# A change to a kernel

A Trainium2 kernel in raw Bass. Each change is traced through the code before it is run; then its result is given, and at the end why.

## The inputs

From the reference program:

~~~python
kernel_name = 'mk_macaron_d1_jaxref_r4_484ca6'
~~~

The reference program's inputs, by name, type and shape:

~~~text
L0_attn_x: float32 [32, 512, 256]
L0_attn_Wq: float32 [256, 256]
L0_attn_Wk: float32 [256, 256]
L0_attn_Wv: float32 [256, 256]
L0_attn_Wf: float32 [256, 256]
L0_attn_g_norm_w: float32 [64]
L0_attn_Wo: float32 [256, 256]
L0_ffn_m1: float32 [256, 64]
L0_ffn_m2: float32 [64, 16, 64]
L0_ffn_mb: float32 [16, 64]
L0_ffn_w1: float32 [256, 16, 64]
L0_ffn_w2: float32 [64, 16, 256]
L0_ffn_b2: float32 [256]
~~~

## The kernel

This version passes the check below. Parts that the changes do not touch are left out, as marked.

~~~python
from contextlib import ExitStack
import concourse.bass as bass
from concourse import mybir
P = 128
class Tile:
    def __init__(self, n0, base, tiles, i=None, unroll=2):
        self.n = n0 if i is None else i * unroll + n0
        self.row = self.n - base
        self.slot = n0 % 2
        self.half = n0 // 2 if i is None else i * (unroll // 2) + n0 // 2
        self.ring = n0 % 4
        self.chunk = (n0 - base) % 4
        self.quarter = n0 // 4 if i is None else i * (unroll // 4) + n0 // 4
        self.seq = (n0 - base) // 4 if i is None else i * (unroll // 4) + (n0 - base) // 4
        self.last = base + tiles
    def has(self, lag):
        return not isinstance(self.n, int) or 0 <= self.n - lag < self.last
def after(eng, sem, tile, lag=0):
    if tile.has(lag):
        eng.wait_ge(sem, tile.n + (1 - lag))
def after_dma(eng, sems, tile, lag=0):
    if tile.has(lag):
        eng.wait_ge(sems[tile.slot], tile.half * 16 + 16 * (1 - lag // 2))
def after_ring_dma(eng, sems, tile, lag=0):
    if tile.has(lag):
        back, ring = divmod(tile.ring - lag, 4)
        eng.wait_ge(sems[ring], tile.quarter * 16 + 16 * (1 + back))
class Phase:
    def __init__(self, stages, tiles, base, unroll, longest_lag, starts_at, opening=None, closing=None):
        self.stages = [(*entry, 0)[:3] for entry in stages]
        self.tiles, self.base, self.unroll, self.starts_at = tiles, base, unroll, starts_at
        self.opening, self.closing = opening, closing
        low = min(o for _, o, _ in self.stages)
        high = max(o for _, o, _ in self.stages)
        self.first, self.end = -high, tiles - low
        self.loop_from = -(-(longest_lag - low) // unroll) * unroll
        self.trips = (tiles - high - self.loop_from) // unroll
        self.loop_to = self.loop_from + self.trips * unroll
    def step(self, s, i=None):
        if s == self.first and self.opening:
            self.opening()
        for stage, offset, extra in self.stages:
            if i is not None or 0 <= s + offset < self.tiles + extra:
                stage(Tile(self.base + s + offset, self.base, self.tiles, i, self.unroll))
        if s == self.end - 1 and self.closing:
            self.closing()
def flow(eng, *phases):
    draining = []
    for phase in phases:
        filling = [(phase.starts_at + s, 1, phase, s) for s in range(phase.first, phase.loop_from)]
        for _, _, which, s in sorted(draining + filling, key=lambda e: e[:2]):
# ... lines 52 to 56 left out
    for _, _, which, s in draining:
        which.step(s)
def build(nc, a, out, tiles, d_model, d_ff, d2, d_low, heads):
    f32, f16, bf16 = mybir.dt.float32, mybir.dt.float16, mybir.dt.bfloat16
# ... lines 61 to 75 left out
    HD = d_model // heads
    PAIRS = d_model // P
# ... lines 78 to 82 left out
    with ctx:
        def sb(name, shape, dt=f32):
            return ctx.enter_context(nc.sbuf_tensor(name, shape, dt))
        def sem(name):
            return ctx.enter_context(nc.semaphore(name))
        def pair(name):
            return [sem(f"{name}0"), sem(f"{name}1")]
        def four(name):
            return [sem(f"{name}{r}") for r in range(4)]
        banks = ctx.enter_context(nc.psum_tensor("banks", [P, 8 * BANK], f32))
        def bank(first, count=1):
# ... lines 94 to 112 left out
        x_in = sb("x_in", [P, 2, d_model])
        x_res = sb("x_res", [P, 2, d_model])
        x_out = sb("x_out", [P, 2, d_model])
        step = sb("step", [P, GROUPS, d2 + 2], bf16)
        low_h1 = sb("low_h1", [P, 2, P], f16)
        low_hl = sb("low_hl", [P, 2, P], f16)
# ... lines 119 to 125 stand in the diff
        gates_out = sb("gates_out", [P, 2, 2, d_model])
        att_x_res = sb("att_x_res", [P, 2, d_model])
        att_x_out = sb("att_x_out", [P, 2, d_model])
        names = ["w1", "w2", "m1", "m2", "mb"]
        loaded = {n: sem(f"loaded_{n}") for n in names + ["b2", "wqkfv", "wo", "g"]}
        mb_rows_placed = sem("mb_rows_placed")
        ident_zeroed, ident_made = sem("ident_zeroed"), sem("ident_made")
        far_zeroed = sem("far_zeroed")
        consts_set, norm_consts_set = sem("consts_set"), sem("norm_consts_set")
        highs_made, lows_made = sem("highs_made"), sem("lows_made")
        mb_chain = sem("mb_chain")
        MASKS = 5 + P // HD
        masks_zeroed, masks_made, wo_scaled = sem("masks_zeroed"), sem("masks_made"), sem("wo_scaled")
        class Norm:
            def __init__(self, tag, x):
# ... lines 141 to 149 left out
                self.stats_made, self.moments_made = sem(f"{tag}_stats_made"), sem(f"{tag}_moments_made")
                self.var_eps_made, self.rstd_made = sem(f"{tag}_var_eps_made"), sem(f"{tag}_rstd_made")
                self.centred, self.normed = sem(f"{tag}_centred"), sem(f"{tag}_normed")
                self.turned = sem(f"{tag}_turned")
                self.high_made, self.low_made = sem(f"{tag}_xT_high_made"), sem(f"{tag}_xT_low_made")
            def load(self, sp, t, src_t):
                after(sp, self.centred, t, lag=2)
                sp.dma_start(self.x[:, t.slot], src_t[t.row]).then_inc(self.loaded[t.slot], 16)
# ... lines 158 to 169 left out
            def centre(self, pool, t):
                after(pool, self.moments_made, t)
                nc.gpsimd.tensor_tensor(self.var_eps[:, t.slot], self.moments[:, t.slot, 1:2], eps_col[:, 0:1],
                                        ALU.add).then_inc(self.var_eps_made, 1)
                after(pool, self.var_eps_made, t)
                nc.gpsimd.tensor_tensor(self.rstd[:, t.slot], self.var_eps[:, t.slot], minus_half[:, 0:1],
                                        ALU.pow).then_inc(self.rstd_made, 1)
                nc.gpsimd.tensor_tensor(self.xc[:, t.slot], self.x[:, t.slot],
                                        self.moments[:, t.slot, 0:1].broadcast_to([P, d_model]), ALU.subtract
                                        ).then_inc(self.centred, 1)
                after(pool, self.rstd_made, t)
                after(pool, self.centred, t)
                after(pool, self.turned, t, lag=2)
                nc.gpsimd.tensor_tensor(self.xn[:, t.slot], self.xc[:, t.slot],
                                        self.rstd[:, t.slot].broadcast_to([P, d_model]), ALU.mult
                                        ).then_inc(self.normed, 1)
            def turn(self, pe, t, xT_ps):
                after(pe, self.normed, t)
                after(pe, self.low_made, t, lag=1)
                for k in range(KD):
                    last = nc.tensor.transpose(xT_ps[:, k * P:(k + 1) * P], self.xn[:, t.slot, k * P:(k + 1) * P],
                                               ident32[:, :])
                last.then_inc(self.turned, 1)
# ... lines 193 to 197 left out
            def low(self, dve, t, xT_ps):
                after(dve, self.high_made, t)
                nc.vector.tensor_tensor(self.xT_hl[:, t.ring, 1], xT_ps.rearrange("p (k t) -> p k t", k=KD),
                                        self.xT_hl[:, t.ring, 0], ALU.subtract).then_inc(self.low_made, 1)
        norm = Norm("ffn", x_in)
        norm2 = Norm("att", x_out)
        with ExitStack() as staging:
# ... lines 205 to 248 left out
            def make_ffn_consts(pool):
# ... lines 250 to 261 left out
                nc.gpsimd.memset(eps_sum_col[:, :], EPS * HD).then_inc(norm_consts_set, 1)
# ... lines 263 to 266 left out
            def make_attention_consts(pool):
# ... lines 268 to 279 left out
                nc.gpsimd.tensor_tensor(tri_f[:, :], causal[:, :], half_f[:, :],
                                        ALU.subtract).then_inc(masks_made, 1)
# ... lines 282 to 289 left out
            def round_low_rank(act):
                nc.scalar.preload_act_table_set("natural_log_exp_and_others")
                act.wait_ge(loaded["m1"], 32)
                nc.scalar.activation(m1_hl[:, 0], m1_f[:, :, :], ACT.Copy, scale=S_LOW).then_inc(highs_made, 1)
                act.wait_ge(loaded["m2"], 32)
                nc.scalar.activation(m2_high2[:, :], m2_f[:, :], ACT.Copy, scale=S_LOW).then_inc(highs_made, 1)
            def round_up(act):
                act.wait_ge(loaded["w1"], 16)
                nc.scalar.activation(w1_hl[:, 0], w1_f[:, :, :], ACT.Copy, scale=S_UP).then_inc(highs_made, 1)
            def round_down(act):
                act.wait_ge(loaded["w2"], 32)
                nc.scalar.activation(w2_hl[:, 0], w2_f[:, :, :], ACT.Copy, scale=S_DOWN).then_inc(highs_made, 1)
                act.wait_ge(loaded["b2"], 16)
                nc.scalar.activation(half_b2[:, :], b2_f[:, :], ACT.Copy, scale=0.5).then_inc(highs_made, 1)
            def round_attention(act):
                act.wait_ge(loaded["wqkfv"], 64)
                nc.scalar.activation(wqkfv_hl[:, 0], wqkfv_f[:, :, :, :].rearrange("p k n d -> p k (n d)"),
                                     ACT.Copy, scale=S_ATT).then_inc(highs_made, 1)
                act.wait_ge(wo_scaled, 1)
                nc.scalar.activation(wo_hl[:, 0], wo_f[:, :, :], ACT.Copy, scale=S_ATT).then_inc(highs_made, 1)
# ... lines 310 to 313 left out
            def rest_of_low_rank_in(dve):
                dve.wait_ge(highs_made, 1)
                nc.vector.scalar_tensor_tensor(m1_hl[:, 1], m1_f[:, :, :], S_LOW, m1_hl[:, 0],
                                               ALU.mult, ALU.subtract).then_inc(lows_made, 1)
            def first_parts_of_bias(dve):
# ... lines 319 to 321 left out
                nc.vector.scalar_tensor_tensor(mb_rest[:, 0], mb_f[:, :], S_LOW, mb_parts[:, 0],
                                               ALU.mult, ALU.subtract).then_inc(mb_chain, 1)
# ... lines 324 to 334 left out
            def rest_of_up(dve):
                dve.wait_ge(highs_made, 3)
                nc.vector.scalar_tensor_tensor(w1_hl[:, 1], w1_f[:, :, :], S_UP, w1_hl[:, 0],
                                               ALU.mult, ALU.subtract).then_inc(lows_made, 1)
            def rest_of_down(dve):
                dve.wait_ge(highs_made, 4)
                nc.vector.scalar_tensor_tensor(w2_hl[:, 1], w2_f[:, :, :], S_DOWN, w2_hl[:, 0],
                                               ALU.mult, ALU.subtract).then_inc(lows_made, 1)
# ... lines 343 to 347 left out
            def rest_of_attention(dve):
                dve.wait_ge(highs_made, 6)
                nc.vector.scalar_tensor_tensor(wqkfv_hl[:, 1],
                                               wqkfv_f[:, :, :, :].rearrange("p k n d -> p k (n d)"), S_ATT,
                                               wqkfv_hl[:, 0], ALU.mult, ALU.subtract).then_inc(lows_made, 1)
                dve.wait_ge(highs_made, 7)
                nc.vector.scalar_tensor_tensor(wo_hl[:, 1], wo_f[:, :, :], S_ATT, wo_hl[:, 0],
                                               ALU.mult, ALU.subtract).then_inc(lows_made, 1)
        def three(dst, left, right, blocks):
            last = None
            for k in range(blocks):
                for lp, rp in ((0, 0), (0, 1), (1, 0)):
                    last = nc.tensor.matmul(dst, left(lp, k), right(rp, k), start=(k == 0 and lp == rp),
# ... lines 361 to 367 left out
        def ffn_phase(src, dst, base, starts_at, low_ps, res_ps, xT_ps, x1T_ps=None, projected=None):
# ... lines 369 to 371 left out
            D = d_model
# ... lines 373 to 376 left out
            def is_first(t):
                return isinstance(t.n, int) and t.row == 0
            def on_sync(sp):
                def load_residual(t):
                    after(sp, out_made, t, lag=2)
                    sp.dma_start(x_res[:, t.slot], src_t[t.row]).then_inc(res_loaded[t.slot], 16)
                def store(t):
# ... lines 384 to 392 stand in the diff
                def begin():
                    if in_first:
                        load_low_rank_in(sp)
# ... lines 396 to 398 left out
                def finish_stores():
                    for s in range(2):
                        if in_first:
                            sp.wait_ge(qkvf_stored[s], 16 * tiles // 2)
                            sp.wait_ge(gates_stored[s], 16 * tiles // 2)
                        sp.wait_ge(out_stored[s], 16 * (base + tiles) // 2)
                if in_first:
# ... lines 406 to 412 stand in the diff
                return Phase(stages, tiles, base, UNROLL, LONGEST_LAG, starts_at, begin, finish_stores)
            def on_gpsimd(pool):
                def add_bias(t):
# ... lines 416 to 420 left out
                stages = [(add_bias, -1), (lambda t: norm.centre(pool, t), 4)]
                def gate_low(t):
                    after(pool, S["gate_high"], t)
# ... lines 424 to 431 stand in the diff
                return Phase(stages, tiles, base, UNROLL, LONGEST_LAG, starts_at)
            def on_scalar(act):
                def mid_high(t):
# ... lines 435 to 438 left out
                def low_high(t):
                    after(act, low_done, t)
                    after(act, logits_done, t, lag=2)
                    nc.scalar.activation(low_hl[:, t.slot], low_ps, ACT.Copy).then_inc(low_high_made, 1)
                    nc.scalar.activation(low_h1[0:d_low, t.slot], low_ps[0:d_low, :],
                                         ACT.Copy).then_inc(low_h1_made, 1)
                def swish(t):
                    nc.scalar.preload_act_table_set("silu_and_others")
                    after(act, qk_projected, t)
# ... lines 448 to 456 stand in the diff
                                         ).then_inc(S["gate_exp"], 1)
                    after(act, S["gate_exp"], t)
                    after(act, S["gate_logsig"], t, lag=2)
                    nc.scalar.activation(lnone[:, t.slot], absgate[:, t.slot], ACT.Ln, bias=1.0
                                         ).then_inc(S["gate_ln"], 1)
                def gate_high(t):
                    after(act, S["gate_logsig"], t)
                    after_dma(act, gates_stored, t, lag=2)
                    nc.scalar.activation(gates_out[:, t.slot, 1], logsig[:, t.slot], ACT.Exp, scale=GATE)
                    nc.scalar.activation(halves_of(gates_out[:, t.slot])[:, 0], logsig[:, t.slot], ACT.Copy
                                         ).then_inc(S["gate_high"], 1)
                def scale_vf(t):
# ... lines 469 to 481 stand in the diff
                return Phase([(low_high, 2), high, (mid_high, 0)], tiles, base, UNROLL, LONGEST_LAG, starts_at)
            def on_vector(dve):
                groups = runmax[:, :].rearrange("p (g d) -> p g d", g=GROUPS)
# ... lines 485 to 503 left out
                def mid_low(t):
                    after(dve, mid_high_made, t)
                    nc.vector.scalar_tensor_tensor(midT_hl[:, t.slot, 1], mid_ps[t.slot], 0.0,
                                                   midT_hl[:, t.slot, 0], ALU.max,
                                                   ALU.subtract).then_inc(mid_low_made, 1)
                def low_low(t):
                    after(dve, low_high_made, t)
                    nc.vector.tensor_tensor(low_hl[d_low:P, t.slot], low_ps[d_low:P, :],
                                            low_hl[d_low:P, t.slot], ALU.subtract).then_inc(low_low_made, 1)
# ... lines 513 to 521 left out
                def low_of_x1(t):
                    after(dve, norm.stats_made, t, lag=-7)
                    after(dve, norm2.stats_made, t, lag=-1)
                    norm2.low(dve, t, x1T_ps)
# ... lines 526 to 532 stand in the diff
                              (lambda t: norm2.stats(dve, t, out_made), -2), (low_of_x1, -3),
                              (lambda t: norm.aggregate(dve, t), 4), (lambda t: norm2.aggregate(dve, t), -2),
                              (first_only(rest_of_low_rank_in, dve), 4), (first_only(first_parts_of_bias, dve), 4),
                              (lambda t: norm.low(dve, t, xT_ps), 3), (first_only(rest_of_low_rank_out, dve), 3),
# ... lines 537 to 541 left out
                stages = [(finish, -2), (lambda t: norm.stats(dve, t), 4), (low_low, 2), (first_max, 1),
# ... lines 543 to 545 left out
            def on_tensor(pe):
# ... lines 547 to 558 left out
                def turn_x1(t):
                    after(pe, runmax_made, t, lag=-3)
                    norm2.turn(pe, t, x1T_ps)
                def mask_logits(t):
                    if is_first(t) and in_first:
                        pe.wait_ge(highs_made, 2)
                        pe.wait_ge(lows_made, 2)
                        pe.wait_ge(mb_rows_placed, 16)
# ... lines 567 to 572 stand in the diff
                    after(pe, runmax_made, t, lag=1)
                    if in_first:
                        after(pe, norm.low_made, t, lag=-2)
                        after(pe, norm2.low_made, t, lag=4)
                    for c in range(2):
                        cols = slice(c * BANK, (c + 1) * BANK)
                        nc.tensor.matmul(logits_ps[:, cols], low_hl[:, t.slot], m2_high2[:, cols],
                                         start=True, stop=False)
                        last = nc.tensor.matmul(logits_ps[:, cols], low_h1[:, t.slot], m2_low_mb[:, cols],
                                                start=False, stop=True)
                    last.then_inc(logits_done, 1)
                def up(t):
# ... lines 585 to 589 left out
                    elif isinstance(t.n, int) and t.row == 1 and not in_first:
                        pe.wait_ge(S["logit_made"], tiles)
                        pe.wait_ge(S["decay_col_made"], tiles // CHUNKS * (CHUNKS - 1))
# ... lines 593 to 603 left out
                def pick(t):
# ... lines 605 to 607 left out
                    for c in range(KF):
                        cols = slice(c * P, (c + 1) * P)
                        last = nc.tensor.matmul(mid_ps[t.slot][:, cols], unpicked[:, t.slot, cols],
                                                far_ident[:, :], start=False, stop=True,
                                                skip_group_check=True)
                    last.then_inc(mid_picked, 1)
# ... lines 614 to 639 left out
                def project_qk(t):
# ... lines 641 to 646 left out
                    three(qkvf_ps[:, D:2 * D], lambda p, k: x1T[:, t.ring, p, k],
                          lambda p, k: wqkfv_hl[:, p, k, D:2 * D], KD).then_inc(qk_projected, 1)
                def project_vf(t):
# ... lines 650 to 654 left out
                    three(qkvf_ps[:, :], lambda p, k: norm2.xT_hl[:, t.ring, p, k],
                          lambda p, k: wqkfv_hl[:, p, k, 2 * D:4 * D], KD).then_inc(vf_projected, 1)
                if in_first:
                    stages = [(turn_x, 3), (turn_x1, -3), (up, 0), (pick, 0), (project_vf, -5), (low_rank, 2), (mask_logits, 1),
                              (project_qk, -5), (down, -1)]
                else:
                    stages = [(mask_logits, 1), (low_rank, 2), (up, 0), (pick, 0), (turn_x, 3), (down, -1)]
                return Phase(stages, tiles, base, UNROLL, LONGEST_LAG, starts_at)
            return on_sync, on_gpsimd, on_scalar, on_vector, on_tensor
        def attention_phase(src, projected, dst, starts_at):
# ... lines 665 to 667 left out
            D = d_model
            fb = sb
            bank_G, bank_T, bank_state, bank_pair = bank(0), bank(1), bank(2), bank(3, 2)
            bank_logits, bank_PtT, bank_o = bank(5), bank(6), bank(7)
            L_ps, col_ps = bank_logits[:, 0:D], bank_logits[:, D:D + PAIRS]
            o_ps, out_ps = bank_o[:, 0:D], bank_o[:, D:2 * D]
# ... lines 674 to 680 stand in the diff
            expnG = fb("expnG", [P, 2, D])
            decay_rows = fb("decay_rows", [P, 4, D])
# ... lines 683 to 689 stand in the diff
            minus_top = fb("minus_top", [P, 2, heads])
            prob = fb("prob", [P, 2, D])
            total = fb("total", [P, 2, heads])
            inv_total = fb("inv_total", [P, 2, heads])
            Pt = fb("Pt", [P, 2, D])
            state = fb("state", [P, 2, 2, PAIRS, P])
            state_sum = fb("state_sum", [P, 2, PAIRS, P])
# ... lines 697 to 708 left out
            def pairs_of(ap):
                return ap.rearrange("p (a c) -> p a c", a=PAIRS)
# ... lines 711 to 714 left out
            def after_chunk(eng, sem, t, counted, lag=0):
                chunk = (t.chunk - lag) % CHUNKS
                if chunk in counted and t.has(lag):
                    seq = t.seq + (t.chunk - lag) // CHUNKS
                    eng.wait_ge(sem, seq * len(counted) + chunk - counted[0] + 1)
            def after_last_chunk(eng, sem, t, counted, lag):
                if (t.chunk - lag) % CHUNKS not in counted:
                    lag += 1
                after_chunk(eng, sem, t, counted, lag)
            def on_sync(sp):
                def load_gates(t):
                    after(sp, S["St_made"], t, lag=4)
                    sp.dma_start(gates[:, t.ring], gates_by_tile[t.row]).then_inc(gates_loaded[t.ring], 16)
                def load_mixed(t):
                    if t.chunk:
                        after_chunk(sp, S["decay_col_done"], t, LATER, lag=4)
                        sp.dma_start(mixed[:, t.ring], mixed_rows[t.row - 1, :, 0:1]
                                     ).then_inc(mixed_loaded[t.ring], 16)
                def load_qkv(t):
                    after(sp, S["o_done"], t, lag=4)
                    sp.dma_start(qkv[:, t.ring], projected[t.row]).then_inc(qkv_loaded[t.ring], 16)
                def load_residual(t):
                    after(sp, S["att_res_added"], t, lag=2)
                    sp.dma_start(x_res[:, t.slot], src_t[t.row]).then_inc(res_loaded[t.slot], 16)
                def store(t):
                    after(sp, S["att_res_added"], t)
                    sp.dma_start(dst_t[t.row], x_out[:, t.slot]).then_inc(att_stored[t.slot], 16)
                def begin():
                    for s in range(2):
                        sp.wait_ge(qkvf_stored[s], 16 * 16)
# ... lines 745 to 782 left out
            def on_scalar(act):
                def exp_sums(t):
# ... lines 785 to 789 left out
                    nc.scalar.activation(expG[:, t.ring], G_ps, ACT.Exp).then_inc(S["expG_made"], 1)
                    if t.chunk:
                        after_chunk(act, S["decay_own_made"], t, LATER, lag=4)
                        nc.scalar.activation(decay_rows[:, t.ring], decay_ps, ACT.Exp
                                             ).then_inc(S["decay_rows_made"], 1)
                        after_chunk(act, S["decay_col_done"], t, LATER)
                        after_chunk(act, S["Hv_made"], t, LATER, lag=4)
                        nc.scalar.activation(decay_col[:, t.ring], col_ps, ACT.Exp
                                             ).then_inc(S["decay_col_made"], 1)
# ... lines 799 to 807 stand in the diff
                    after(act, S["inv_total_made"], t, lag=2)
                    for h in range(heads):
                        cols = slice(h * HD, (h + 1) * HD)
                        last = nc.scalar.activation(prob[:, t.slot, cols], logit[:, t.slot, cols], ACT.Exp,
                                                    bias=minus_top[:, t.slot, h:h + 1],
                                                    accum_out=total[:, t.slot, h:h + 1])
                    last.then_inc(S["prob_made"], 1)
                def evacuate_PtT(t):
                    after(act, S["PtT_done"], t)
                    after(act, S["o_done"], t, lag=2)
                    nc.scalar.activation(PtT[:, t.slot], pairs_of(PtT_ps), ACT.Copy).then_inc(S["PtT_made"], 1)
# ... lines 819 to 831 left out
            def on_vector(dve):
                def make_St(t):
# ... lines 834 to 836 left out
                    nc.vector.scalar_tensor_tensor(St[:, t.ring], gates[:, t.ring, 1], 1.0, expnG[:, t.slot],
                                                   ALU.subtract, ALU.mult, reverse0=True
                                                   ).then_inc(S["St_made"], 1)
                def mask_AB(t):
# ... lines 841 to 843 left out
                    which = slice(0 if has_A else 1, 2 if has_B else 1)
                    count = which.stop - which.start
                    after(dve, S["A_done"], t)
                    after(dve, S["B_done"], t, lag=2)
                    after(dve, S["L_done"], t, lag=2)
                    after(dve, S["o_done"], t, lag=4)
                    nc.vector.tensor_tensor(
                        masked[:, t.slot, :, which].rearrange("p z b (a t) -> p z (b a) t", a=PAIRS),
                        pair_ps[:, :, which].rearrange("p z b (a t) -> p z (b a) t", a=PAIRS),
# ... lines 853 to 858 stand in the diff
                    after(dve, S["prob_made"], t, lag=2)
                    nc.vector.scalar_tensor_tensor(logit[:, t.slot], L_ps, QK_SCALE,
                                                   expG[:, t.ring], ALU.mult, ALU.mult
# ... lines 862 to 889 left out
                def decay_Hv(t):
                    if t.chunk:
# ... lines 892 to 894 left out
                        for a in range(PAIRS):
                            last = nc.vector.scalar_tensor_tensor(
                                state[:, t.slot, 1, a], state_sum[:, 1, a], decay_col[:, t.ring, a:a + 1],
                                own_head[:, :], ALU.mult, ALU.mult)
                        last.then_inc(S["Hv_made"], 1)
                def divide_o(t):
# ... lines 901 to 906 left out
                def sum_squares(t):
# ... lines 908 to 910 left out
                def o_low(t):
                    after(dve, S["o_high_made"], t)
                    nc.vector.tensor_tensor(oT[:, t.slot, 1], pairs_of(oT_ps), oT[:, t.slot, 0],
                                            ALU.subtract).then_inc(S["o_low_made"], 1)
                def finish(t):
                    after(dve, S["proj_done"], t)
                    after_dma(dve, res_loaded, t)
                    after_dma(dve, att_stored, t, lag=2)
# ... lines 919 to 925 stand in the diff
            def on_tensor(pe):
                def is_first(t):
                    return isinstance(t.n, int) and t.n == 0
                def transpose_kSt(t):
                    if is_first(t):
                        pe.wait_ge(runmax_made, tiles)
                        pe.wait_ge(norm.low_made, tiles)
# ... lines 933 to 963 stand in the diff
                        if t.chunk:
                            nc.tensor.matmul(dst[:, a * P:(a + 1) * P], left[:, a],
                                             state[:, t.slot, which, a], start=True, stop=True)
                        for z in range(2):
                            at = a * P + z * HD
                            last = nc.tensor.matmul(dst[:, at:at + HD], inner[:, z, a * P:(a + 1) * P],
                                                    right[:, at:at + HD], start=(t.chunk == 0),
                                                    stop=True,
                                                    skip_group_check=True)
                    last.then_inc(done, 1)
# ... lines 974 to 979 left out
                def read_out(t):
                    if is_first(t):
                        pe.wait_ge(swish_made, tiles)
# ... lines 983 to 987 left out
                def update_states(t):
                    if t.chunk < CHUNKS - 1:
                        if is_first(t):
                            pe.wait_ge(norm2.low_made, tiles)
                        after_last_chunk(pe, S["state_sum_made"], t, EARLIER, lag=1)
                        k, v = qkv[:, t.ring, 1], qkv[:, t.ring, 2]
                        for n, (left, right) in enumerate(((k, St[:, t.ring]), (St[:, t.ring], v))):
                            for a in range(PAIRS):
                                cols = slice(a * P, (a + 1) * P)
                                at = (n * PAIRS + a) * P
                                last = nc.tensor.matmul(bank_state[:, at:at + P], left[:, cols], right[:, cols],
                                                        start=True, stop=True)
                        last.then_inc(S["update_done"], 1)
                def log_gate_sums(t):
# ... lines 1002 to 1008 left out
                    for part in range(2):
                        last = nc.tensor.matmul(G_ps, ramp16[:, :], now[:, part],
                                                start=(part == 0), stop=(part == 1))
                    if t.chunk:
                        after_ring_dma(pe, mixed_loaded, t)
                        between = halves_of(mixed[:, t.ring])
                        for part in range(2):
                            last = nc.tensor.matmul(decay_ps, ones16[:, :], between[:, part],
                                                    start=(part == 0), stop=(part == 1))
                    last.then_inc(S["G_done"], 1)
                    if t.chunk:
                        after(pe, S["logit_made"], t, lag=2)
                        after_last_chunk(pe, S["decay_col_made"], t, LATER, lag=1)
                        for a in range(PAIRS):
                            for part in range(2):
                                last = nc.tensor.matmul(col_ps[:, a:a + 1],
                                                        between[:, part, a * P:(a + 1) * P], ones16[:, 0:1],
                                                        start=(part == 0), stop=(part == 1))
                        last.then_inc(S["decay_col_done"], 1)
# ... lines 1028 to 1036 left out
                def transpose_o(t):
# ... lines 1038 to 1040 left out
                    for a in range(PAIRS):
                        last = nc.tensor.transpose(oT_ps[:, a * P:(a + 1) * P], o_norm[:, t.slot, a * P:(a + 1) * P],
                                                   ident32[:, :])
                    last.then_inc(S["o_turned"], 1)
                def transpose_Pt(t):
# ... lines 1046 to 1048 left out
                    for a in range(PAIRS):
                        last = nc.tensor.transpose(PtT_ps[:, a * P:(a + 1) * P], Pt[:, t.slot, a * P:(a + 1) * P],
                                                   ident32[:, :])
                    last.then_inc(S["PtT_done"], 1)
                return Phase([(transpose_kSt, 1), (logits, 0), (products_A, 1),
# ... lines 1054 to 1056 left out
            return on_sync, on_gpsimd, on_scalar, on_vector, on_tensor
        res_loaded, out_stored, att_stored = pair("res_loaded"), pair("out_stored"), pair("att_stored")
        qk_projected, vf_projected = sem("qk_projected"), sem("vf_projected")
# ... lines 1060 to 1071 stand in the diff
            "o_done", "o_raw_made", "o_sq_made", "o_sum_made", "o_sum_eps_made", "o_rms_made",
            "o_norm_made", "o_turned", "o_high_made", "o_low_made",
            "proj_done", "att_res_added")}
        low_done, low_high_made = sem("low_done"), sem("low_high_made")
        low_h1_made, low_low_made = sem("low_h1_made"), sem("low_low_made")
        logits_done, runmax_made, step_made = sem("logits_done"), sem("runmax_made"), sem("step_made")
        unpicked_made, mid_picked = sem("unpicked_made"), sem("mid_picked")
        mid_high_made, mid_low_made = sem("mid_high_made"), sem("mid_low_made")
# ... lines 1080 to 1086 stand in the diff
        SECOND_AT = ATTENTION_AT + tiles + 3
        sync_1, gpsimd_1, scalar_1, vector_1, tensor_1 = ffn_phase(
            a["x"], x1, 0, 0, bank(0)[:, d_model:d_model + P], bank(0)[:, 0:d_model],
            bank(1)[:, 0:d_model], bank(2)[:, 0:d_model], projected)
        sync_2, gpsimd_2, scalar_2, vector_2, tensor_2 = attention_phase(x1, projected, x2, ATTENTION_AT)
        sync_3, gpsimd_3, scalar_3, vector_3, tensor_3 = ffn_phase(
            x2, out, tiles, SECOND_AT, bank(0)[:, 0:P], bank(7)[:, 0:d_model], bank(0)[:, d_model:2 * d_model])
# ... lines 1094 to 1114 left out
def kernel(**inputs):
# ... lines 1116 to 1128 left out
    tokens, d_model = arrays["in_L0_attn_x"].shape
# ... lines 1130 to 1135 left out
~~~

## The check

Each version is built for the chip and then run in the instruction-level simulator with its race detector on. The run must end, and the outputs must be finite and agree with the reference within bounds. A version can fail by a data race, a semaphore race, a deadlock, NaN or inf, wrong values, a read of memory that it has not written, or a refusal by the build. The simulator fills memory that was never written with NaN and refuses most reads of bytes that still belong to an earlier tile.

## Change 1, to the kernel above

~~~diff
--- before.py
+++ after.py
@@ -119,7 +119,7 @@
         runmax = sb("runmax", [P, d_ff])
         unpicked = sb("unpicked", [P, 2, d_ff], bf16)
         midT_hl = sb("midT_hl", [P, 2, 2, KF, P], f16)
-        qkvf_out = sb("qkvf_out", [P, 2, 4, d_model])
+        qkvf_out = sb("qkvf_out", [P, 2, 5, d_model])
         absgate = sb("absgate", [P, 2, d_model])
         lnone = sb("lnone", [P, 2, d_model])
         logsig = sb("logsig", [P, 2, d_model])
@@ -384,9 +384,8 @@
                     after(sp, out_made, t)
                     sp.dma_start(dst_t[t.row], x_out[:, t.slot]).then_inc(out_stored[t.slot], 16)
                 def store_projected(t):
-                    after(sp, vf_scaled, t)
-                    after(sp, swish_made, t)
-                    sp.dma_start(projected[t.row], qkvf_out[:, t.slot, 0:3]).then_inc(qkvf_stored[t.slot], 16)
+                    after(sp, q_low_made, t)
+                    sp.dma_start(projected[t.row], qkvf_out[:, t.slot, 0:4]).then_inc(qkvf_stored[t.slot], 16)
                 def store_gates(t):
                     after(sp, S["gate_low"], t)
                     sp.dma_start(gates_by_tile[t.row], gates_out[:, t.slot]).then_inc(gates_stored[t.slot], 16)
@@ -406,7 +405,7 @@
                     stages = [(lambda t: norm.load(sp, t, src_t), 5), (first_only(load_up, sp), 5),
                               (load_residual, 0), (store, -2),
                               (first_only(load_down, sp), 3), (first_only(load_attention, sp), 2),
-                              (store_projected, -6),
+                              (store_projected, -7),
                               (store_gates, -8)]
                 else:
                     stages = [(lambda t: norm.load(sp, t, src_t), 5), (load_residual, 0), (store, -2)]
@@ -424,8 +423,13 @@
                     high_low = halves_of(gates_out[:, t.slot])
                     nc.gpsimd.tensor_tensor(high_low[:, 1], logsig[:, t.slot], high_low[:, 0], ALU.subtract
                                             ).then_inc(S["gate_low"], 1)
+                def q_low(t):
+                    after(pool, q_high_made, t)
+                    q_hl = halves_of(qkvf_out[:, t.slot, 3:4])
+                    nc.gpsimd.tensor_tensor(q_hl[:, 1], qkvf_out[:, t.slot, 0], q_hl[:, 0], ALU.subtract
+                                            ).then_inc(q_low_made, 1)
                 if in_first:
-                    stages += [(lambda t: norm2.centre(pool, t), -2), (gate_low, -7),
+                    stages += [(lambda t: norm2.centre(pool, t), -2), (q_low, -6), (gate_low, -7),
                                (first_only(make_attention_consts, pool), 0)]
                     return Phase(stages, tiles, base, UNROLL, LONGEST_LAG, starts_at,
                                  lambda: make_ffn_consts(pool))
@@ -448,9 +452,13 @@
                     nc.scalar.activation(qkvf_out[:, t.slot, 0:2], qkvf_ps[:, :].rearrange("p (n d) -> p n d", n=2),
                                          ACT.Silu, scale=1.0 / S_ATT).then_inc(swish_made, 1)
                     nc.scalar.preload_act_table_set("natural_log_exp_and_others")
+                def q_high(t):
+                    after(act, swish_made, t)
+                    nc.scalar.activation(halves_of(qkvf_out[:, t.slot, 3:4])[:, 0], qkvf_out[:, t.slot, 0], ACT.Copy
+                                         ).then_inc(q_high_made, 1)
                 def gate_softplus(t):
                     after(act, vf_scaled, t)
-                    nc.scalar.activation(absgate[:, t.slot], qkvf_out[:, t.slot, 3], ACT.Abs
+                    nc.scalar.activation(absgate[:, t.slot], qkvf_out[:, t.slot, 4], ACT.Abs
                                          ).then_inc(S["gate_abs"], 1)
                     after(act, S["gate_abs"], t)
                     nc.scalar.activation(absgate[:, t.slot], absgate[:, t.slot], ACT.Exp, scale=-1.0
@@ -469,13 +477,13 @@
                     after(act, vf_projected, t)
                     after_dma(act, qkvf_stored, t, lag=2)
                     after(act, S["gate_logsig"], t, lag=2)
-                    nc.scalar.activation(qkvf_out[:, t.slot, 2:4], qkvf_ps[:, :].rearrange("p (n d) -> p n d", n=2),
+                    nc.scalar.activation(qkvf_out[:, t.slot, 2:5:2], qkvf_ps[:, :].rearrange("p (n d) -> p n d", n=2),
                                          ACT.Copy, scale=1.0 / S_ATT).then_inc(vf_scaled, 1)
                 high = (lambda t: norm.high(act, t, xT_ps, mid_picked), 3)
                 if in_first:
                     stages = [high, (first_only(round_up, act), 3), (lambda t: norm2.high(act, t, x1T_ps, qk_projected), -3),
                               (mid_high, 0), (scale_vf, -5), (low_high, 2), (first_only(round_down, act), 2),
-                              (swish, -5), (gate_softplus, -5), (gate_high, -6),
+                              (swish, -5), (q_high, -5), (gate_softplus, -5), (gate_high, -6),
                               (first_only(round_attention, act), -1)]
                     return Phase(stages, tiles, base, UNROLL, LONGEST_LAG, starts_at,
                                  lambda: round_low_rank(act))
@@ -526,7 +534,7 @@
                 def gate_logsig(t):
                     after(dve, S["gate_ln"], t)
                     after(dve, S["gate_low"], t, lag=2)
-                    nc.vector.scalar_tensor_tensor(logsig[:, t.slot], qkvf_out[:, t.slot, 3], 0.0, lnone[:, t.slot],
+                    nc.vector.scalar_tensor_tensor(logsig[:, t.slot], qkvf_out[:, t.slot, 4], 0.0, lnone[:, t.slot],
                                                    ALU.min, ALU.subtract).then_inc(S["gate_logsig"], 1)
                 if in_first:
                     stages = [(finish, -2), (gate_logsig, -6), (lambda t: norm.stats(dve, t), 4),
@@ -567,6 +575,7 @@
                         pe.wait_ge(consts_set, 3)
                     elif is_first(t):
                         pe.wait_ge(S["T_made"], tiles)
+                        pe.wait_ge(S["k_low_made"], tiles)
                         pe.wait_ge(S["state_sum_made"], tiles // CHUNKS * (CHUNKS - 1))
                     after(pe, low_low_made, t)
                     after(pe, low_h1_made, t)
@@ -674,7 +683,7 @@
             PtT_ps, oT_ps = bank_PtT[:, 0:D], bank_PtT[:, D:2 * D]
             G_ps, decay_ps = bank_G[:, 0:D], bank_G[:, D:2 * D]
             pair_ps = bank_pair[:, :].rearrange("p (z b c) -> p z b c", z=2, b=2)
-            qkv = fb("qkv", [P, 4, 3, D])
+            qkv = fb("qkv", [P, 4, 4, D])
             gates = fb("gates", [P, 4, 2, D])
             mixed = fb("mixed", [P, 4, 1, D])
             expG = fb("expG", [P, 4, D])
@@ -683,7 +692,8 @@
             decay_own = fb("decay_own", [P, 4, D])
             decay_col = fb("decay_col", [P, 4, PAIRS])
             St = fb("St", [P, 4, D])
-            kT_StT = fb("kT_StT", [P, 4, 2, PAIRS, P])
+            kT_hl = fb("kT_hl", [P, 2, 2, PAIRS, P], f16)
+            StT = fb("StT", [P, 4, PAIRS, P])
             PtT = fb("PtT", [P, 2, PAIRS, P])
             masked = fb("masked", [P, 2, 2, 2, PAIRS * P])
             logit = fb("logit", [P, 2, D])
@@ -799,9 +809,11 @@
                 def evacuate_T(t):
                     after(act, S["T_done"], t)
                     after(act, S["B_done"], t, lag=4)
-                    nc.scalar.activation(kT_StT[:, t.ring],
-                                         bank_T[:, :].rearrange("p (n a t) -> p n a t", n=2, a=PAIRS),
-                                         ACT.Copy).then_inc(S["T_made"], 1)
+                    after(act, S["A_done"], t, lag=2)
+                    nc.scalar.activation(kT_hl[:, t.slot, 0], pairs_of(bank_T[:, 0:D]), ACT.Copy
+                                         ).then_inc(S["k_high_made"], 1)
+                    nc.scalar.activation(StT[:, t.ring], pairs_of(bank_T[:, D:2 * D]), ACT.Copy
+                                         ).then_inc(S["T_made"], 1)
                 def softmax_exp(t):
                     after(act, S["minus_top_made"], t)
                     after(act, S["Pt_made"], t, lag=2)
@@ -853,6 +865,10 @@
                         causal[:, :].rearrange("p (z b t) -> p z b t", z=1, b=1
                                                ).broadcast_to([P, 2, count * PAIRS, P]),
                         ALU.mult).then_inc(S["AB_masked"], 1)
+                def k_low(t):
+                    after(dve, S["k_high_made"], t)
+                    nc.vector.tensor_tensor(kT_hl[:, t.slot, 1], pairs_of(bank_T[:, 0:D]), kT_hl[:, t.slot, 0],
+                                            ALU.subtract).then_inc(S["k_low_made"], 1)
                 def scale_logits(t):
                     after(dve, S["L_done"], t)
                     after(dve, S["expG_made"], t)
@@ -919,7 +935,7 @@
                     nc.vector.scalar_tensor_tensor(x_out[:, t.slot], out_ps, HD ** 0.5 / S_ATT,
                                                    x_res[:, t.slot], ALU.mult, ALU.add
                                                    ).then_inc(S["att_res_added"], 1)
-                return Phase([(divide_o, -2), (decay_Hv, 0), (sum_squares, -2), (scale_logits, 0),
+                return Phase([(divide_o, -2), (decay_Hv, 0), (k_low, 1), (sum_squares, -2), (scale_logits, 0),
                                (mask_AB, 1, 2), (finish, -4), (add_states, 0), (decay_Hk, 1), (o_low, -3),
                                (invert_totals, 0), (make_St, 2)],
                              tiles, base, UNROLL, LONGEST_LAG, starts_at)
@@ -933,31 +949,35 @@
                     after_ring_dma(pe, qkv_loaded, t)
                     after(pe, S["St_made"], t)
                     after(pe, S["T_made"], t, lag=1)
+                    after(pe, S["k_low_made"], t, lag=1)
                     for n, rows in enumerate((qkv[:, t.ring, 1], St[:, t.ring])):
                         for a in range(PAIRS):
                             at = (n * PAIRS + a) * P
                             last = nc.tensor.transpose(bank_T[:, at:at + P], rows[:, a * P:(a + 1) * P],
                                                        ident32[:, :])
                     last.then_inc(S["T_done"], 1)
-                def head_products(which, left, right, done):
-                    for z in range(2):
-                        rows = slice(z * HD, (z + 1) * HD)
-                        for a in range(PAIRS):
-                            last = nc.tensor.matmul(pair_ps[:, z, which, a * P:(a + 1) * P],
-                                                    left(rows, a), right(rows, a), start=True, stop=True)
-                    last.then_inc(done, 1)
                 def products_A(t):
                     if is_first(t):
                         pe.wait_ge(mid_low_made, tiles)
-                    after(pe, S["T_made"], t)
+                    after(pe, S["k_low_made"], t)
                     after(pe, S["AB_masked"], t, lag=1)
-                    qT = pairs_of(qkv[:, t.ring, 0])
-                    head_products(0, lambda r, a: kT_StT[r, t.ring, 0, a], lambda r, a: qT[r, a], S["A_done"])
+                    qT = halves_of(qkv[:, t.ring, 3:4]).rearrange("p n (a t) -> p n a t", a=PAIRS)
+                    for a in range(PAIRS):
+                        for kp, qp in ((0, 0), (0, 1), (1, 0)):
+                            for z in range(2):
+                                rows = slice(z * HD, (z + 1) * HD)
+                                last = nc.tensor.matmul(pair_ps[:, z, 0, a * P:(a + 1) * P], kT_hl[rows, t.slot, kp, a],
+                                                        qT[rows, qp, a], start=(kp == qp), stop=(kp == 1))
+                    last.then_inc(S["A_done"], 1)
                 def products_B(t):
                     after(pe, S["PtT_made"], t)
                     pe.wait_ge(S["AB_masked"], t.n + 2)
-                    head_products(1, lambda r, a: kT_StT[r, t.ring, 1, a], lambda r, a: PtT[r, t.slot, a],
-                                  S["B_done"])
+                    for a in range(PAIRS):
+                        for z in range(2):
+                            rows = slice(z * HD, (z + 1) * HD)
+                            last = nc.tensor.matmul(pair_ps[:, z, 1, a * P:(a + 1) * P], StT[rows, t.ring, a],
+                                                    PtT[rows, t.slot, a], start=True, stop=True)
+                    last.then_inc(S["B_done"], 1)
                 def with_state(t, dst, left, which, made, inner, right, done):
                     after_chunk(pe, made, t, LATER)
                     for a in range(PAIRS):
@@ -1060,12 +1080,13 @@
         swish_made, vf_scaled = sem("swish_made"), sem("vf_scaled")
         qkvf_stored, qkvf_ps = pair("qkvf_stored"), bank(7)
         gates_stored = pair("gates_stored")
+        q_high_made, q_low_made = sem("q_high_made"), sem("q_low_made")
         def halves_of(gates):
             return gates[:, 0].bitcast(f16).rearrange("p (n d) -> p n d", n=2)
         S = {n: sem(n) for n in (
             "gate_abs", "gate_exp", "gate_ln", "gate_logsig", "gate_high", "gate_low",
             "G_done", "expG_made", "expnG_made", "decay_rows_made", "decay_own_made",
-            "decay_col_done", "decay_col_made", "St_made", "T_done", "T_made",
+            "decay_col_done", "decay_col_made", "St_made", "T_done", "T_made", "k_high_made", "k_low_made",
             "A_done", "B_done", "AB_masked", "L_done", "logit_made", "minus_top_made", "prob_made",
             "inv_total_made", "Pt_made", "PtT_done", "PtT_made",
             "update_done", "state_sum_made", "Hk_made", "Hv_made",
@@ -1080,7 +1101,7 @@
         res_done, res_biased, out_made = sem("res_done"), sem("res_biased"), sem("out_made")
         x1 = nc.dram_tensor("x1", [tiles * P, d_model], f32, kind="Internal").ap()
         x2 = nc.dram_tensor("x2", [tiles * P, d_model], f32, kind="Internal").ap()
-        projected = nc.dram_tensor("projected", [tiles, P, 3, d_model], f32, kind="Internal").ap()
+        projected = nc.dram_tensor("projected", [tiles, P, 4, d_model], f32, kind="Internal").ap()
         gates_d = nc.dram_tensor("gates_d", [tiles * P, 2, d_model], f32, kind="Internal").ap()
         gates_by_tile = gates_d.rearrange("(t p) n d -> t p n d", p=P)
         ATTENTION_AT = tiles + 3
~~~

### Trace

1. The hunks, in order.
 - `qkvf_out` goes from 4 to 5 planes.
 - `store_projected` waits on `q_low_made` only, stores planes 0:4, and moves from -6 to -7.
 - GpSimd gains `q_low` at -6 and ScalarE gains `q_high` at -5; the forget plane moves from 3 to 4.
 - `scale_vf` writes planes `2:5:2`.
 - `mask_logits` of the second FFN gains a `k_low_made` wait.
 - `qkv` grows to 4 planes; `kT_StT` becomes `kT_hl` (f16, 2 slots) and `StT` (f32, 4 rings).
 - `evacuate_T` becomes two activations; VectorE gains `k_low` at 1.
 - `head_products` goes; `products_A` becomes three f16 passes and `products_B` is inlined.
 - Four semaphores are added, and `projected` gets 4 planes.

2. Planes. `2:5:2` selects 2 and 4: v lands in 2, the gate in 4. `gate_softplus` and `gate_logsig` both read 4. Swish writes 0 and 1. `halves_of(qkvf_out[:, t.slot, 3:4])` takes a [P,1,D] view, drops to [P,D], bitcasts to 2D f16 values and splits them into two halves. `q_high` fills half 0 and `q_low` half 1, so every byte of plane 3 is written before the store.

3. Does the store still follow `scale_vf` with `vf_scaled` dropped? The chain is `q_low_made` <- `q_high_made` <- `swish_made`. In ScalarE's list `(scale_vf, -5)` comes before `(swish, -5)`, and the Trainium skill's PSUM page calls the ScalarE queue strict FIFO. The kernel already leans on this in `gate_high`, whose first activation carries no increment. The v plane is ready.

4. Overwrites two tiles later. `scale_vf(t)` waits on `qkvf_stored` with lag 2, and that store followed `q_low(t-2)`. Swish and `q_high` of tile t come behind `scale_vf(t)` on ScalarE. Plane 4 is guarded by `after(act, S["gate_logsig"], t, lag=2)`. Slots are safe.

5. Can the later store deadlock the first phase? At step s, `scale_vf(s-5)` waits for the store of tile s-7, now in SP step s. That SP step first needs `out_made(s-2)`, which VectorE's first stage `(finish, -2)` gives in step s from PE's `down` in step s-1. PE's `project_qk` in step s-1 concerns tile s-6, whose `scale_vf` needs the store of s-8 in SP step s-1. Each edge goes to an earlier step or an earlier stage. `q_low(s-7)` runs in GpSimd step s-1 after `q_high(s-7)` in ScalarE step s-2. No cycle.

6. Drain into attention. The last store is at step tiles+6, and `finish_stores` at tiles+7 (lowest offset still -8) follows it. `begin` waits for 16*16 per slot, 32 tiles; the passing code needs that many tiles stored before its drain is finished, so there are well more than 32 tiles and one step of delay leaves room. `load_qkv(4)` waits for `o_done(0)`, hence all swishes, hence the store of tile tiles-3 at SP step tiles+4. Its offset is unprinted, but the lag of 4 in steady state allows 3 at most, as `read_out` comes after `logits` at 0. That puts the load at tiles+4 or later, and if draining stages go first on a tie, the store is issued. The sort key's first fields for draining entries are in an omitted part.

7. `kT_hl` in two slots. `evacuate_T` waits on `A_done` lag 2 before writing slot t%2; `k_low(t)` writes the second half after `k_high_made(t)`, behind the same wait. `StT[t.ring]` keeps `B_done` lag 4. Both reuses close.

8. Removed wait: `products_A` no longer waits on `T_made`. Who covers `StT` for `products_B(t)`? `transpose_kSt(t+1)` waits on T_made(t) for all but the last tile. For the last, `PtT_made` comes from ScalarE after the `StT` activation: PtT needs the A product, which needs `k_low`, which needs `k_high`, and `StT` is the next activation. FIFO completes it first.

9. Accumulation in `products_A`. Passes (0,0), (0,1), (1,0) give start True/False/False and stop False/False/True. z=0 and z=1 are different PSUM banks, and each bank sees one row tile only. Pair a=1 starts, clearing the bank's bits, after a=0 in that bank has all three passes. `products_B` clears bits only, and A's data stays. Both operands are f16, contraction 64 rows at 0 or 64, equal on both sides. The dropped low*low term is about 2^-22.

10. `k_low` reads one PSUM input and one SBUF input and writes f16 to SBUF: legal. `transpose_kSt` waits on `k_low_made` lag 1 before rewriting bank_T, and the second FFN waits on all of them before its logits.

11. Suspicion: `k_low` starts on `k_high_made`, while ScalarE's next activation reads `bank_T[:, D:2*D]`. Nothing orders VectorE's read of `bank_T[:, 0:D]` against it. The Trainium skill's PSUM page says that such a read against a read on one bank and quadrant raises a collision on silicon. No byte is written by either, so this is no ordinary data race. Whether the simulator's detector counts two reads of one bank is not shown. `low_high`/`low_low` overlap two reads similarly but on different partitions, so they do not settle it. This stays open.

12. `k_low(1)` stands before `scale_logits(0)` on VectorE. It needs the transposes, PE's first stage, and `evacuate_T`. ScalarE's stage list is left out; an `evacuate_T` behind `softmax_exp` or the column exponent would close a cycle. No printed line shows that.

13. Space: `qkvf_out` gains 2 planes in all and `qkv` 4; 4 `kT_StT` rings with 2 parts shrink to smaller buffers. For d_model of 256 that is +2 +4 -2 KiB. The total cannot be formed. Four more semaphores are a small growth.

14. Weighing: data, slots, flags and drain close on printed lines. The riskiest new access is the read of bank_T by `k_low` beside ScalarE's read of its other half; bytes are protected by `after(pe, S["k_low_made"], t, lag=1)`, but the bank overlap is not. The hidden ScalarE order is the second risk. The forecast is a pass, with a bank conflict as the likeliest failure.

Verdict before the run: it passes the check (chance of passing: 69 in 100).

### Result

The version failed with a data race.

~~~text
PsumBankConflict: PSUM bank conflict (core 0): DVE READ(banks) and the earlier Activation READ(banks) both use PSUM bank 1, partitions 0-31, and nothing orders them: the earlier instruction is Activation instruction #1657 and engine DVE is only synchronized with Activation instructions through #1656.
Prior Instruction I-2815 : ACT Activation out=[dt.float32@StT_set:[[1024, 128], [1, 256]]] in=[dt.float32@banks_set+768:[[4096, 128], [1, 256]], 0, 1, 0] func=ActivationFunctionType.Copy  update:S[T_made]++1
Current Instruction I-4551 : DVE TensorTensor wait:S[k_high_made]>=1 out=[dt.float16@kT_hl_set+256:[[1024, 128], [1, 256]]] in=[dt.float32@banks_set+512:[[4096, 128], [1, 256]], dt.float16@kT_hl_set:[[1024, 128], [1, 256]]] op=AluOpType.subtract  update:S[k_low_made]++1
~~~

## Trying a fix

Step 11 found it: Activation #1657 (I-2815), the `StT` copy, reads `banks_set+768`; `k_low` (I-4551) reads `banks_set+512` after `k_high_made`, which covers only #1656. `k_low` must also follow `T_made`, the increment of ScalarE's last read of `bank_T`.

~~~diff
--- before.py
+++ after.py
@@ -868,4 +868,5 @@
                 def k_low(t):
                     after(dve, S["k_high_made"], t)
+                    after(dve, S["T_made"], t)
                     nc.vector.tensor_tensor(kT_hl[:, t.slot, 1], pairs_of(bank_T[:, 0:D]), kT_hl[:, t.slot, 0],
                                             ALU.subtract).then_inc(S["k_low_made"], 1)
~~~

`T_made` comes from the very read that the message names, and the next transposes wait for `k_low_made`, so both evacuations of `bank_T` are ordered on each side. The new wait adds no cycle: the `StT` copy follows `k_high` on ScalarE with no wait between. No space or semaphore is added. What remains is a fault later in the attention phase, in stage orders left out, that this stop hid. Chance of passing: 87 in 100.

The patched version passed the check.

The run confirms that ordering `k_low` behind `T_made` clears the conflict and that no later fault was hidden; the patched version was not run on a chip. The patch cures the fault. It gives up only the overlap of `k_low` with the `StT` copy, which was the fault itself. The kept wait on `k_high_made` is now implied, since `T_made` is raised later on the same in-order engine.

## Why change 1 failed

Two engines' accesses to one PSUM bank and quadrant need an order, even when both are reads of separate columns; the message applies that rule and the Trainium skill's PSUM page states it. Before the change one activation read all of `bank_T`, VectorE had no `k_low` to read it, and the next transposes waited for `T_made`.

A chip can be harmed (not run): the same page reports that overlapping ScalarE and VectorE reads on one bank and quadrant raised `PSUM_COLLISION` on every execute measured, and that colliding readers mostly get wrong data.

The trace in hindsight. Step 11 found the exact pair and then left it open: "Whether the simulator's detector counts two reads of one bank is not shown." The printed check does not name bank conflicts, but the PSUM page that step 11 had just cited counts reads against reads, and that should have set the forecast. The missing order could be read from printed lines. Step 14 ranked it as a risk beneath a pass instead.

Step 11 was right that its comparison does not settle the question. `low_low` also reads beside a later ScalarE read, but it takes `low_ps[d_low:P, :]` against `low_ps[0:d_low, :]`, a split by partitions that `k_low` lacks.

Step 14 counts the drain among the things that "close on printed lines", although step 6 rests it on a sort key whose first fields for draining entries are left out. Step 12's possible cycle did not stop the patched version, which kept `k_low` in its place in VectorE's list and finished the check.

To carry over. When one PSUM evacuation is split into two instructions and a second engine starts reading the bank after the first of them, check that its wait covers the last access to that bank and quadrant, reads of other columns included.
